# A change to a kernel

A Trainium2 kernel in raw Bass. Each change is traced through the code before it is run; then its result is given, and at the end why.

## The inputs

From the reference program:

~~~python
kernel_name = 'mk_gnn_ffn_d4_gnn_r16_ae2ca6'
~~~

The reference program's inputs, by name, type and shape:

~~~text
x: float32 [3125, 256]
src: int32 [100000]
dst: int32 [100000]
edge_attr_2: float32 [100000, 2]
edge_attr_3: float32 [100000, 3]
edge_weight: float32 [100000]
L0_gnn_W: float32 [256, 256]
L0_gnn_b: float32 [256]
L0_gnn_W1: float32 [256, 256]
L0_gnn_b1: float32 [256]
L0_gnn_W2: float32 [256, 256]
L0_gnn_b2: float32 [256]
L0_ffn_router_w: float32 [8, 256]
L0_ffn_w1: float32 [8, 256, 256]
L0_ffn_b1: float32 [8, 256]
L0_ffn_w2: float32 [8, 256, 256]
L0_ffn_b2: float32 [8, 256]
L1_gnn_W_forward: float32 [64, 256]
L1_gnn_W_reverse: float32 [64, 256]
L1_gnn_attn_forward: float32 [1, 4, 64]
L1_ffn_Wr: float32 [256, 8]
L1_ffn_br: float32 [8]
L1_ffn_ln_g: float32 [8, 256]
L1_ffn_ln_b: float32 [8, 256]
L1_ffn_W1: float32 [8, 256, 1024]
L1_ffn_b1: float32 [8, 1024]
L1_ffn_W2: float32 [8, 1024, 256]
L1_ffn_b2: float32 [8, 256]
L2_gnn_W: float32 [256, 256]
L2_gnn_a_src: float32 [8, 32]
L2_gnn_a_dst: float32 [8, 32]
L2_gnn_edge_W: float32 [256, 3]
L2_gnn_edge_b: float32 [256]
L2_gnn_bias: float32 [256]
L2_ffn_Wg: float32 [8, 256]
L2_ffn_bg: float32 [8]
L2_ffn_W1: float32 [8, 1024, 256]
L2_ffn_b1: float32 [8, 1024]
L2_ffn_W2: float32 [8, 256, 1024]
L2_ffn_b2: float32 [8, 256]
L3_gnn_W: float32 [3, 256, 256]
L3_gnn_b: float32 [3, 256]
L3_ffn_gate_w: float32 [256, 8]
L3_ffn_gate_b: float32 [8]
L3_ffn_w1: float32 [8, 256, 1024]
L3_ffn_b1: float32 [8, 1024]
L3_ffn_w2: float32 [8, 1024, 256]
L3_ffn_b2: float32 [8, 256]
~~~

## The kernel

This version passes the check below. Parts that the changes do not touch are left out, as marked.

~~~python
import math
from contextlib import ExitStack
import numpy as np
import concourse.bass as bass
from concourse import mybir
F32 = mybir.dt.float32
BF16 = mybir.dt.bfloat16
I32 = mybir.dt.int32
ALU = mybir.AluOpType
ACT = mybir.ActivationFunctionType
AX = mybir.AxisListType
P = 128
# ... lines 13 to 19 left out
U = 16
# ... lines 21 to 31 left out
UN = 5
# ... lines 33 to 41 left out
TOK = 512
# ... lines 43 to 77 left out
def cols(t, start, count):
    return t[:, bass.ds(start, count)]
# ... lines 80 to 122 left out
def rank_edges(nc, S, o, beside=None):
# ... lines 124 to 247 left out
    rank_edges(nc, S, by_dst, beside=by_src)
    degrees(nc, S, beside=by_dst)
# ... lines 250 to 257 left out
def degrees(nc, S, beside):
# ... lines 259 to 262 left out
    with Phase(nc, "degree") as ph:
# ... lines 264 to 266 left out
        with nc.Block() as block:
# ... lines 268 to 274 left out
            def _(dve):
# ... lines 276 to 300 left out
                dve.sem_inc(s_deg, 1)
# ... lines 302 to 311 left out
            def _(pe):
                pe.sem_inc(s_mm, 4)
# ... lines 314 to 343 left out
def pipeline(eng, *stages, as_given=False):
    stages = stages if as_given else sorted(stages, key=lambda s: -s[0])
    for b in range(U):
        for lag, stage in stages:
            if b >= lag:
                stage(0, b - lag)
    with eng.Fori(1, LOOPS) as i:
        for b in range(U):
            for lag, stage in stages:
                stage(i if b >= lag else i - 1, (b - lag) % U)
    for b in range(max(lag for lag, _ in stages)):
        for lag, stage in stages:
            if b < lag:
                stage(LOOPS - 1, U + b - lag)
def buffers(region):
    at = [0]
    def take(count, width, dtype=F32):
        words = count * width * (2 if dtype == BF16 else 4) // 4
        v = region[:, at[0]:at[0] + words]
        at[0] += words
        assert at[0] <= region.shape[-1]
        if dtype != F32:
            v = v.bitcast(dtype)
        return v.rearrange("p (b n) -> p b n", b=count)
    return take
# ... lines 369 to 375 left out
def aggregate(nc, S, label, rec, width, ends, weighted):
# ... lines 377 to 380 left out
    with Phase(nc, label) as ph:
# ... lines 382 to 384 left out
        s_hot, s_mm, s_acc = ph.sem("one_hot"), ph.sem("tiles_multiplied"), ph.sem("tiles_added")
        with nc.Block() as block:
# ... lines 387 to 390 left out
            def _(dve):
                def one_hot(i, b):
# ... lines 393 to 405 left out
                dve.sem_inc(s_acc, 1)
                pipeline(dve, (0, one_hot), (3, add))
            @block.tensor
            def _(pe):
                pe.sem_inc(s_mm, U)
# ... lines 411 to 416 left out
def score_edges(nc, S):
    take = buffers(S.T)
    G, IB = take(U, 8), take(1, U)[:, 0, :].bitcast(I32)
    half = U // 2
    tmp = [take(half, 4) for _ in range(4)]
    C3 = view3(S.C, 8)
    rec = view3(S.rec_d, RW)
    with Phase(nc, "l1score") as ph:
# ... lines 425 to 428 left out
        with nc.Block() as block:
            @block.gpsimd
            def _(pool):
                pool.sem_inc(s_done, U)
# ... lines 433 to 451 left out
    with Phase(nc, "l1softmax") as ph:
        s_dve, s_top, s_all, s_neg, s_exp = (ph.sem(n) for n in ("vector_step", "partition_maxima", "maxima", "negated", "exponentials"))
# ... lines 454 to 464 left out
                dve.tensor_scalar(neg, allmax, -1.0, None, ALU.mult).then_inc(s_neg, 1)
                dve.memset(C3[:, :, 4:5], 1.0)
                dve.memset(C3[:, :, 5:8], 0.0)
            @block.gpsimd
            def _(pool):
                pool.wait_ge(s_top, 1)
                pool.partition_all_reduce(allmax, top, P, S.RMAX).then_inc(s_all, 1)
            @block.scalar
            def _(act):
                act.wait_ge(s_neg, 1)
                for h in range(HEADS1):
                    act.activation(C3[:, :, h:h + 1], C3[:, :, h:h + 1], ACT.Exp, bias=neg[:, h:h + 1]).then_inc(s_exp, 1)
                act.wait_ge(s_exp, HEADS1)
def attend_edges(nc, S):
    clear_accumulator(nc, S)
    take = buffers(S.T)
    G, IB = take(U, P), take(1, U)[:, 0, :].bitcast(I32)
    hot, m0, m, R = take(8, P), take(8, F1), take(4, F1), take(8, AW)
    rec, C3 = S.rec_d, view3(S.C, 8)
    with Phase(nc, "l1attend") as ph:
        s_rows, gathered = S.rows_gathered, S.gathered
        S.gathered += LOOPS * 16
        s_index = ph.sem("indices_copied")
        s_fwd, s_msg, s_ready, s_mm, s_acc = (ph.sem(n) for n in (
            "forward_scaled", "message", "rows_weighted", "tiles_multiplied", "tiles_added"))
        with nc.Block() as block:
            @block.gpsimd
            def _(pool):
                gather(pool, S, rec, RW, S.rows128, G, IB, s_rows, s_msg, s_index)
            @block.scalar
            def _(act):
                with act.Fori(0, LOOPS) as i:
                    for b in range(U):
                        t = i * U + b
                        act.wait_ge(s_rows[b], gathered + i * 16 + 16)
                        act.wait_ge(s_mm, t + U - 7)
                        act.copy(R[:, b % 8, D:AW], cols(S.C, t * 8, 8))
                        act.activation(m0[:, b % 8, :], G[:, b, 0:F1], ACT.Copy,
                                       scale=word(rec, RW, t, 2)).then_inc(s_fwd, 1)
            @block.vector
            def _(dve):
                def one_hot(i, b):
                    dve.tensor_scalar(hot[:, b % 8, :], S.iota, word(rec, RW, i * U + b, 1), None, ALU.is_equal)
                def message(i, b):
                    t = i * U + b
                    dve.wait_ge(s_fwd, t + 1)
                    dve.scalar_tensor_tensor(m[:, b % 4, :], G[:, b, F1:2 * F1], word(rec, RW, t, 3), m0[:, b % 8, :],
                                             ALU.mult, ALU.add).then_inc(s_msg, 1)
                def weigh(i, b):
                    t = i * U + b
                    dve.wait_ge(s_msg, t + U + 1)
                    p = C3[:, bass.ds(t, 1), 0:4].rearrange("p a h -> p (a h)").unsqueeze(2)
                    dve.tensor_tensor(R[:, b % 8, 0:D].rearrange("p (h f) -> p h f", h=HEADS1),
                                      spread(m[:, b % 4, :].unsqueeze(1), [P, HEADS1, F1]),
                                      spread(p, [P, HEADS1, F1]), ALU.mult).then_inc(s_ready, 1)
                def add(i, b):
                    if b % 2 == 0:
                        return
                    t = i * U + b
                    dve.wait_ge(s_mm, t + U + 1)
                    n = node_tile(nc, dve, S.ends_d, t)
                    a = S.A[:, bass.ds(n * AW, AW)]
                    dve.wait_ge(s_acc, i * (U // 2) + b // 2 + 1)
                    dve.tensor_tensor(a, a, S.ps[:, b // 2 % 4, 0:AW], ALU.add).then_inc(s_acc, 1)
                dve.sem_inc(s_acc, 1)
                dve.sem_inc(s_msg, U)
                pipeline(dve, (0, one_hot), (1, message), (2, weigh), (5, add))
            @block.tensor
            def _(pe):
                pe.sem_inc(s_mm, U)
                with pe.Fori(0, LOOPS) as i:
                    for b in range(U):
                        t = i * U + b
                        pe.wait_ge(s_ready, t + 1)
                        pe.matmul(S.ps[:, b // 2 % 4, 0:AW], hot[:, b % 8, :], R[:, b % 8, :],
                                  start=(b % 2 == 0), stop=(b % 2 == 1)).then_inc(s_mm, 1)
def edge_logits(nc, S):
    take = buffers(S.T)
    G, IB = take(U, 8), take(1, U)[:, 0, :].bitcast(I32)
    hot, hotT, enc, prod = take(4, P, BF16), take(2, P), take(2, D), take(2, D)
# ... lines 545 to 551 stand in the diff
    sel = take(8, P, BF16)[0:8]
    idb = take(1, P, BF16)[:, 0, :]
    EW = take(1, GROUP * D, BF16)[0:parts, 0, :]
    left = S.A[0:parts, 0:GROUP * D]
    some = S.A[0:parts, GROUP * D:2 * GROUP * D].bitcast(BF16)[:, 0:GROUP * D]
    pick = S.A[0:parts, 2 * GROUP * D:2 * GROUP * D + 3]
    a_parts = S.A[:, 0:NT // GROUP * 3 * words // 2].bitcast(BF16).rearrange("p (g n) -> p g n", n=3 * words)
    a_left = S.C[:, 0:NT * 4]
    hotp = lambda j: S.ps[:, j, 0:P // 2].bitcast(BF16)
    attp = lambda j: S.ps[0:parts, j, P:P + P // 2].bitcast(BF16)
    negb = take(1, 2)[:, 0, 0:1]
    rec, C, M, ps = S.rec_d, S.C, S.M, S.ps
    with Phase(nc, "l2logits") as ph:
        s_rows, gathered = S.rows_gathered, S.gathered
        S.gathered += LOOPS * 16
        s_index = ph.sem("indices_copied")
        s_c, s_w, s_split, s_used, s_pm = (ph.sem(n) for n in (
            "constants", "edge_weights", "weights_split", "maxima", "pair_maxima"))
        s_away = ph.sem("row_distance")
        s_hot, s_att, s_tr, s_hotT = (ph.sem(n) for n in ("one_hot", "attributes", "transposed", "one_hot_T"))
        s_dst, s_enc, s_relu = (ph.sem(n) for n in ("dst_rows", "encoded", "encoded_relu"))
        s_prod, s_dots, s_sum, s_al = (ph.sem(n) for n in ("product", "dots", "dots_and_src", "logits"))
        s_alT, s_alTs, s_spread, s_tm, s_store = (ph.sem(n) for n in (
            "logits_T", "logits_T_copied", "logits_spread", "tile_maxima", "logits_stored"))
        with nc.Block() as block:
            @block.sync
            def _(sp):
                for q in range(6):
                    sp.dma_start(left[q * words:(q + 1) * words, :], S.in_edge_w).then_inc(s_w, 16)
                sp.dma_start(pick, S.in_pick).then_inc(s_w, 16)
                sp.wait_ge(s_w, 112)
            @block.gpsimd
            def _(pool):
                pool.sem_inc(s_sum, U)
                gather(pool, S, rec, RW, S.rows8, G, IB, s_rows, s_sum, s_index)
            @block.vector
            def _(dve):
                dve.sem_inc(s_used, 1)
                dve.memset(M, -BIG).then_inc(s_c, 1)
                dve.memset(negb, -BIG).then_inc(s_c, 1)
                dve.tensor_copy(idb, S.ident).then_inc(s_c, 1)
                dve.tensor_copy(sel, spread(S.ident[0:8, 0:8].unsqueeze(2), [8, 8, P])).then_inc(s_c, 1)
                dve.wait_ge(s_c, 4)
                dve.wait_ge(s_w, 112)
                st = Steps(dve, s_split)
                st.then(dve.memset(EW, 0.0))
                for n in range(3):
                    st.then(dve.tensor_copy(some, left))
                    st.then(dve.tensor_tensor(left, left, some, ALU.subtract))
                    st.then(dve.scalar_tensor_tensor(EW, some, pick[:, n:n + 1], EW, ALU.mult, ALU.add))
                of = view3(rec, RW)[:, :, 4:8].rearrange("p (g b) w -> p g b w", b=GROUP)
                a4 = view3(a_left, 4).rearrange("p (g b) w -> p g b w", b=GROUP)
                for n in range(3):
                    part = a_parts[:, :, n * words:(n + 1) * words].rearrange("p g (b w) -> p g b w", w=4)
                    st.then(dve.tensor_copy(part, of if n == 0 else a4))
                    if n < 2:
                        st.then(dve.tensor_tensor(a4, of if n == 0 else a4, part, ALU.subtract))
                def product(i, b):
                    t, j = i * U + b, b % 2
                    dve.wait_ge(s_dst, t + 1)
                    dve.wait_ge(s_relu, t + 3)
                    dve.tensor_tensor(prod[:, j, :], ps[:, 2 + j, 0:D], enc[:, j, :], ALU.mult).then_inc(s_prod, 1)
                def ends_sum(i, b):
# ... lines 615 to 621 stand in the diff
                    t, j = i * U + b, b % 2
# ... lines 623 to 629 stand in the diff
                    dve.tensor_reduce(tm[:, j, :], ps[:, 4 + 2 * j:6 + 2 * j, :].rearrange("p k (h n) -> p (k h) n", h=4),
                                      AX.X, ALU.max).then_inc(s_tm, 1)
                def pair_maxima(i, b):
                    if b % 2 == 1:
                        dve.wait_ge(s_tm, i * U + b + 3)
                        dve.tensor_tensor(pm, tm[:, 0, :], tm[:, 1, :], ALU.max).then_inc(s_pm, 1)
                def maxima(i, b):
                    if b % 2 == 1:
                        pair = i * (U // 2) + b // 2
                        n = node_tile(nc, dve, S.ends_d, i * U + b)
                        v = cols(M, n * 8, 8)
                        dve.wait_ge(s_pm, pair + 1)
# ... lines 642 to 648 stand in the diff
                pe.wait_ge(s_c, 4)
                pe.wait_ge(s_split, 15)
                def transposes(i, b):
                    t, j = i * U + b, b % 2
                    pe.wait_ge(s_hot, t + 1)
                    pe.wait_ge(s_relu, t + 1)
                    last = pe.transpose(hotp(j), hot[:, b % 4, :], idb)
                    if b % GROUP == 0:
                        pe.wait_ge(s_att, i * (U // GROUP) + b // GROUP + 1)
                        last = pe.transpose(attp(j), att[:, b // GROUP % 2, :], idb)
                    last.then_inc(s_tr, 1)
                pair_node = [None]
                def rows(i, b):
                    t, j = i * U + b, b % 2
                    pe.wait_ge(s_hotT, t + 1)
                    pe.matmul(ps[:, j, 2 * P:2 * P + D], attT[0:parts, b // GROUP % 2, :],
                              EW[:, b % GROUP * D:(b % GROUP + 1) * D],
                              start=True, stop=True).then_inc(s_enc, 1)
# ... lines 667 to 679 stand in the diff
                    for k in range(2):
                        pe.matmul(ps[:, 4 + 2 * j + k, :], idb, spread(pen[:, b % 8, :].unsqueeze(1), [P, 4, P]),
                                  start=True, stop=False)
                    for h in range(HEADS2):
# ... lines 684 to 693 stand in the diff
                def attributes(i, b):
                    if b % GROUP == 0:
                        g = b // GROUP % 2
                        of = a_parts[:, bass.ds(i * (U // GROUP) + b // GROUP, 1), :].rearrange("p a n -> p (a n)")
                        at = 0
                        for n in (3, 2, 1):
                            last = act.copy(att[:, g, at:at + n * words], of[:, 0:n * words])
                            at += n * words
                        last.then_inc(s_att, 1)
                def copies(i, b):
                    t, j = i * U + b, b % 2
                    act.wait_ge(s_tr, t + 1)
                    if b % GROUP == 0:
                        act.copy(attT[0:parts, b // GROUP % 2, :], attp(j))
                    act.activation(pen[:, b % 8, :], hotp(j), ACT.Identity, bias=negb, scale=BIG)
                    act.copy(hotT[:, j, :], hotp(j)).then_inc(s_hotT, 1)
# ... lines 710 to 721 stand in the diff
                def one_hot(i, b):
# ... lines 723 to 729 stand in the diff
        with nc.Block() as block:
            @block.vector
            def _(dve):
                st = Steps(dve, s_dve)
                tmp = S.T[:, 0:NT * 4]
                for part in (C[:, 0:NT * 4], C[:, NT * 4:NT * 8], M):
                    v = tmp[:, 0:part.shape[-1]]
                    st.then(dve.tensor_scalar(v, part, 0.2, None, ALU.mult))
                    st.then(dve.tensor_tensor(part, part, v, ALU.max))
                for n in range(3):
                    part = S.Mb[:, n * NB * HEADS2:(n + 1) * NB * HEADS2]
                    st.then(dve.tensor_copy(part, M))
                    st.then(dve.tensor_tensor(M, M, part, ALU.subtract))
def attend_nodes(nc, S):
    clear_accumulator(nc, S)
    take = buffers(S.T)
    G, IB = take(U, D), take(1, U)[:, 0, :].bitcast(I32)
    take = buffers(S.H)
    hot, hotb, hotT, z, R = take(U, P), take(4, P, BF16), take(4, P, BF16), take(2, 8), take(8, AW)
    idb = take(1, P, BF16)[:, 0, :]
    hotp = lambda j: S.ps[:, j, 0:P // 2].bitcast(BF16)
    rec, C, ps = S.rec_d, S.C, S.ps
    with Phase(nc, "l2attend") as ph:
        s_rows, gathered = S.rows_gathered, S.gathered
        S.gathered += LOOPS * 16
        s_index, s_c, s_half = ph.sem("indices_copied"), ph.sem("constants"), ph.sem("one_hot_bf16")
        s_hot, s_tr, s_hotT, s_m, s_z, s_ex, s_R, s_mm, s_acc = (ph.sem(n) for n in (
            "one_hot", "transposed", "one_hot_T", "maxima", "shifted", "exponentials", "rows_weighted",
            "tiles_multiplied", "tiles_added"))
        with nc.Block() as block:
            @block.gpsimd
            def _(pool):
                gather(pool, S, rec, RW, S.rows256, G, IB, s_rows, s_R, s_index)
            @block.vector
            def _(dve):
                dve.tensor_copy(idb, S.ident).then_inc(s_c, 1)
                def one_hot(i, b):
                    dve.tensor_scalar(hot[:, b, :], S.iota, word(rec, RW, i * U + b, 1), None,
                                      ALU.is_equal).then_inc(s_hot, 1)
                def shift(i, b):
                    t, j = i * U + b, b % 2
                    dve.wait_ge(s_m, t + 1)
                    dve.tensor_tensor(z[:, j, :], cols(C, t * 8, 8), ps[:, 2 + j, 0:8],
                                      ALU.subtract).then_inc(s_z, 1)
                def weigh(i, b):
                    t, j = i * U + b, b % 2
                    dve.wait_ge(s_ex, t + 1)
                    dve.wait_ge(s_rows[b], gathered + i * 16 + 16)
                    dve.tensor_tensor(R[:, b % 8, 0:D].rearrange("p (h f) -> p h f", h=HEADS2),
                                      G[:, b, :].rearrange("p (h f) -> p h f", h=HEADS2),
                                      spread(R[:, b % 8, D:AW].unsqueeze(2), [P, HEADS2, F2]),
                                      ALU.mult).then_inc(s_R, 1)
                def add(i, b):
                    if b % 2 == 0:
                        return
                    t = i * U + b
                    dve.wait_ge(s_mm, t + 1)
                    n = node_tile(nc, dve, S.ends_d, t)
                    a = S.A[:, bass.ds(n * AW, AW)]
                    dve.wait_ge(s_acc, i * (U // 2) + b // 2 + 1)
                    dve.tensor_tensor(a, a, ps[:, 4 + b // 2 % 4, 0:AW], ALU.add).then_inc(s_acc, 1)
                dve.sem_inc(s_acc, 1)
                dve.sem_inc(s_R, U)
                dve.sem_inc(s_z, 2)
                pipeline(dve, (0, one_hot), (5, shift), (6, weigh), (9, add))
            @block.tensor
            def _(pe):
                pe.wait_ge(s_c, 1)
                def transposes(i, b):
                    t, j = i * U + b, b % 2
                    pe.wait_ge(s_half, t + 1)
                    pe.transpose(hotp(j), hotb[:, b % 4, :], idb).then_inc(s_tr, 1)
                pair_node = [None]
                def maxima(i, b):
                    t, j = i * U + b, b % 2
                    pe.wait_ge(s_hotT, t + 1)
                    pe.wait_ge(s_z, t + 1)
                    if b % 2 == 0:
                        pair_node[0] = node_tile(nc, pe, S.ends_d, t)
                    n = pair_node[0]
# ... lines 810 to 818 left out
                pipeline(pe, (2, transposes), (4, maxima), (7, products))
            @block.scalar
            def _(act):
                def in_bf16(i, b):
                    act.wait_ge(s_hot, i * U + b + 1)
                    act.copy(hotb[:, b % 4, :], hot[:, b, :]).then_inc(s_half, 1)
                def copies(i, b):
                    t, j = i * U + b, b % 2
                    act.wait_ge(s_tr, t + 1)
                    act.copy(hotT[:, b % 4, :], hotp(j)).then_inc(s_hotT, 1)
# ... lines 829 to 832 left out
                pipeline(act, (1, in_bf16), (2, copies), (5, exps))
def layer_stats(nc, S, label, again=False):
# ... lines 835 to 868 left out
def project(nc, S, label, scratch, prepare, prepare_steps, width, weights, finish, finish_steps,
            stores=(), keep=None, loads=(), out_width=AW):
    take = buffers(scratch)
    rows, rowsT, out = take(UN, D), take(UN, D), take(UN, out_width)
    ps = S.ps
    tr = lambda j: ps[:, j % 3, 0:D]
    pr = lambda j: ps[:, 3 + j, 0:width]
    with Phase(nc, label) as ph:
        s_load = ph.sem("weights_loaded")
        s_rows, s_tr, s_rowsT, s_prod, s_out, s_fin, s_prep = (ph.sem(n) for n in (
            "rows_ready", "transposed", "transposed_copied", "multiplied", "finished", "finish_step", "prepare_step"))
        s_kept = ph.sem("kept")
        s_store = [ph.sem(f"stored_{j}") for j in range(UN)]
        with nc.Block() as block:
            @block.sync
            def _(sp):
# ... lines 885 to 888 left out
                if stores:
                    for j in range(UN):
                        sp.sem_inc(s_store[j], 1)
                    with sp.Fori(0, NB // UN) as i:
                        for j in range(UN):
                            t = i * UN + j
                            sp.wait_ge(s_out, t + UN + 1)
                            for c0, c1, dram in stores:
                                sp.dma_start(dram[bass.ds(t * P, P), :], out[:, j, c0:c1]).then_inc(s_store[j], 16)
                    for j in range(UN):
                        sp.wait_ge(s_store[j], 1 + 16 * len(stores) * (NB // UN))
            @block.vector
            def _(dve):
# ... lines 902 to 904 left out
                dve.sem_inc(s_out, UN)
                with dve.Fori(0, NB // UN) as i:
                    prep.at(i * (prepare_steps * UN))
                    fin.at(i * (finish_steps * UN))
                    for j in range(UN):
                        dve.wait_ge(s_tr, i * UN + j + 1)
                        prepare(dve, i * UN + j, rows[:, j, :], prep).then_inc(s_rows, 1)
                    assert prep.n == prepare_steps * UN, (label, prep.n)
                    for j in range(UN):
                        dve.wait_ge(s_prod, i * UN + j + UN + 1)
                        if stores:
                            dve.wait_ge(s_store[j], i * (16 * len(stores)) + 1)
# ... lines 917 to 919 left out
            def _(pe):
                if loads:
                    pe.wait_ge(s_load, 16 * len(loads))
                pe.sem_inc(s_tr, UN)
                pe.sem_inc(s_prod, UN)
                with pe.Fori(0, NB // UN) as i:
                    for j in range(UN):
                        pe.wait_ge(s_rows, i * UN + j + 1)
                        pe.wait_ge(s_rowsT, i * UN + j + UN - 1)
                        for k in range(KD):
                            last = pe.transpose(tr(j)[:, k * P:(k + 1) * P], rows[:, j, k * P:(k + 1) * P], S.ident)
                        last.then_inc(s_tr, 1)
                    for j in range(UN):
# ... lines 933 to 937 left out
                        last.then_inc(s_prod, 1)
            @block.scalar
            def _(act):
                act.sem_inc(s_rowsT, UN)
                with act.Fori(0, NB // UN) as i:
                    for j in range(UN):
                        act.wait_ge(s_tr, i * UN + j + UN + 1)
                        act.wait_ge(s_prod, i * UN + j + 1)
                        if keep is not None:
                            act.wait_ge(s_kept, i * UN + j + 1)
                        act.copy(rowsT[:, j, :], tr(j)).then_inc(s_rowsT, 1)
            @block.gpsimd
            def _(pool):
                if keep is not None:
                    pool.sem_inc(s_kept, UN)
# ... lines 953 to 958 left out
def normalised(S, factor):
    def prepare(dve, t, rows, step):
        return dve.tensor_scalar(rows, cols(S.X, t * D, D), cols(S.mean, t, 1), cols(factor, t, 1),
                                 ALU.subtract, ALU.mult)
    return prepare
def moe_prepare(nc, S, layer, residual=False):
# ... lines 965 to 969 left out
    def prepare(dve, t, rows, step):
        if again:
            step.then(plain(dve, t, rows, step))
            return dve.tensor_scalar(rows, rows, cols(S.rstd2, t, 1), None, ALU.mult)
        if residual:
            step.then(plain(dve, t, rows, step))
            return dve.tensor_tensor(cols(S.X, t * D, D), cols(S.X, t * D, D), rows, ALU.add)
        return plain(dve, t, rows, step)
    def finish(dve, t, product, out, step):
        if again:
            return dve.scalar_tensor_tensor(cols(S.logits, t * EXPERTS, EXPERTS), product, cols(S.inv2, t, 1), bias,
                                            ALU.mult, ALU.add)
        if bias is not None:
            return dve.tensor_tensor(cols(S.logits, t * EXPERTS, EXPERTS), product, bias, ALU.add)
        return dve.tensor_copy(cols(S.logits, t * EXPERTS, EXPERTS), product)
    project(nc, S, f"{layer}router", S.A, prepare, int(again or residual), EXPERTS, wr, finish, 0,
            keep=S.T, out_width=8)
def route(nc, S, layer):
    n = NB * EXPERTS
    take = buffers(S.H)
    flat = lambda: take(1, n)[:, 0, :]
    small = lambda: take(1, NB)[:, 0, :]
# ... lines 992 to 994 left out
    count, upto, owner = take(1, EXPERTS)[:, 0, :], take(1, EXPERTS)[:, 0, :], take(1, 32)[:, 0, 0:tiles]
    counti = take(1, EXPERTS)[:, 0, :].bitcast(I32)
    e3 = lambda ap: view3(ap, EXPERTS)
    wide = lambda ap: spread(ap.unsqueeze(2), [P, NB, EXPERTS])
    with Phase(nc, f"{layer}route") as ph:
        s_dve, s_exp, s_in, s_chosen, s_count = (ph.sem(x) for x in ("vector_step", "exponentials", "shifted", "chosen", "counts"))
        with nc.Block() as block:
            @block.vector
            def _(dve):
# ... lines 1004 to 1017 left out
                def places():
                    dve.sem_inc(s_chosen, 1)
# ... lines 1020 to 1042 left out
                def rows(c, onehot):
# ... lines 1044 to 1054 left out
                if layer == "L3":
# ... lines 1056 to 1061 left out
                    rows(0, first)
# ... lines 1063 to 1065 left out
                if layer != "L0":
                    op(members, first, second, ALU.add)
                    places()
                    rows(0, first)
                    rows(1, second)
# ... lines 1071 to 1103 left out
def place_tokens(nc, S, layer):
    with Phase(nc, f"{layer}tokens") as ph:
        s_rows, s_step = ph.sem("rows_normalised"), ph.sem("once_normalised")
        with nc.Block() as block:
            @block.vector
            def _(dve):
                with dve.Fori(0, NB) as t:
                    rows = cols(S.T, t * D, D)
                    last = dve.tensor_scalar(rows, cols(S.X, t * D, D), cols(S.mean, t, 1), cols(S.rstd, t, 1),
                                             ALU.subtract, ALU.mult)
                    if layer == "L1":
                        last.then_inc(s_step, 1)
                        dve.wait_ge(s_step, t + 1)
                        last = dve.tensor_scalar(rows, rows, cols(S.rstd2, t, 1), None, ALU.mult)
# ... lines 1118 to 1162 left out
def dispatched_experts(nc, S, layer, hidden, func, w1, w2, b2):
# ... lines 1164 to 1172 left out
    ps = S.ps
    rows = lambda table, g: table[bass.ds(g * TOK, TOK), :].rearrange("(p n) d -> p (n d)", p=P)
    with Phase(nc, f"{layer}tiles") as ph:
        s_w = [ph.sem(f"weights_and_tokens_{q}") for q in range(2)]
        s_store = [ph.sem(f"outputs_stored_{q}") for q in range(2)]
        s_tr, s_xT, s_h, s_hT, s_y, s_yb = (ph.sem(x) for x in (
            "tokens_transposed", "tokens_T", "hidden", "hidden_T", "outputs", "biased"))
        with nc.Block() as block:
            @block.sync
            def _(sp):
                def load(g, q):
                    e = owner(nc, S, sp, g)
                    sp.dma_start(X[q], rows(S.tokens, g)).then_inc(s_w[q], 16)
# ... lines 1186 to 1188 left out
                for q in range(2):
                    sp.sem_inc(s_store[q], 16)
                    load(q, q)
                with sp.Fori(1, tiles // 2) as i:
                    for q in range(2):
                        sp.wait_ge(s_yb, (i * 2 + q) * SUB)
                        sp.dma_start(rows(S.outputs, i * 2 + q - 2), Y[q]).then_inc(s_store[q], 16)
                        load(i * 2 + q, q)
                for q in range(2):
                    sp.wait_ge(s_yb, (tiles + q) * SUB)
                    sp.dma_start(rows(S.outputs, tiles - 2 + q), Y[q]).then_inc(s_store[q], 16)
                for q in range(2):
                    sp.wait_ge(s_store[q], 16 + 16 * (tiles // 2))
            @block.tensor
            def _(pe):
                pe.sem_inc(s_y, 1)
                def transposes(i, q):
                    pe.wait_ge(s_w[q], i * 64 + 64)
                    for k in range(KD):
                        for n in range(SUB):
                            last = pe.transpose(ps[:, 6 + k, n * P:(n + 1) * P], X[q][:, n * D + k * P:n * D + (k + 1) * P], S.ident)
# ... lines 1210 to 1235 left out
            def _(act):
                act.sem_inc(s_hT, 2)
# ... lines 1238 to 1247 left out
            def _(dve):
                dve.sem_inc(s_yb, SUB)
# ... lines 1250 to 1260 left out
                def tile(i, q, final):
# ... lines 1262 to 1265 left out
                    dve.wait_ge(s_store[q], i * 16 + 16)
# ... lines 1267 to 1275 left out
def experts(nc, S, layer, hidden, func, w1, w2, b2, target, beside):
# ... lines 1277 to 1285 left out
    ps = S.ps
    per_expert = CHUNKS * CT
    with Phase(nc, f"{layer}experts") as ph:
# ... lines 1289 to 1291 left out
        with nc.Block() as block:
# ... lines 1293 to 1308 left out
            def _(pe):
                pe.sem_inc(s_h, 1)
                pe.sem_inc(s_y, 1)
# ... lines 1312 to 1336 left out
            def _(act):
                act.sem_inc(s_hT, 2)
# ... lines 1339 to 1350 left out
            def _(dve):
                dve.sem_inc(s_yb, 2)
                dve.sem_inc(s_add, 1)
# ... lines 1354 to 1378 left out
def build(nc, a, out):
# ... lines 1380 to 1382 left out
    S.tokens, S.outputs = dram("tokens", (TOK * max(TILES.values()), D)), dram("outputs", (TOK * max(TILES.values()), D))
    S.sorted_d = dram("edges_by_destination", (P * NT + EC, RW))
    S.sorted_s = dram("edges_by_source", (P * NT + EC, 4))
    S.rows256 = dram("node_rows_256", (NP, D))
    S.rows128 = dram("node_rows_128", (NP, P))
    S.rows8 = dram("node_rows_8", (NP, 8))
    S.in_ends, S.raw_d, S.raw_s, S.in_edge_w, S.in_pick = a["ends"], a["records_d"], a["records_s"], a["edge_w"], a["pick"]
    with ExitStack() as ctx:
        def sb(name, width, dtype=F32, parts=P):
            return ctx.enter_context(nc.sbuf_tensor(name, [parts, width], dtype))[:, :]
        S.X, S.H, S.T = sb("X", NB * D), sb("H", NB * AW), sb("T", KD * NP)
        S.A, S.CW, S.rec_d = sb("A", NB * AW), sb("CW", 8192), sb("rec_d", NT * RW)
        S.rec_s, S.C = S.CW[:, 0:NT * 4], S.CW[:, 0:NT * 8]
        S.ends_d, S.ends_s = sb("ends_d", NT, I32, 1), sb("ends_s", NT, I32, 1)
        S.slots, S.weights, S.owners = sb("slots", 2 * NB, I32), sb("weights", 2 * NB), sb("owners", 32, I32, 1)
        S.stage, S.slots_d = sb("stage", UP * (RW + 1)), sb("slots_d", EC)
        S.scrap, S.Mb = sb("scrap", 1), sb("Mb", 3 * NB * HEADS2, BF16)
        S.PRM, S.M = sb("PRM", PARAMS), sb("M", NB * HEADS2)
        S.iota, S.ident, S.before, S.ones = sb("iota", P), sb("ident", P), sb("before", P), sb("ones", P)
        S.logits, S.comb = sb("logits", NB * EXPERTS), sb("comb", NB * EXPERTS)
        (S.mean, S.rstd, S.rstd2, S.inv2, S.dinv, S.out_deg, S.out_norm, S.in_norm, S.both) = (
            sb(name, NB) for name in ("mean", "rstd", "rstd2", "inv2", "dinv", "out_deg", "out_norm", "in_norm", "both"))
        S.ps = ctx.enter_context(nc.psum_tensor("ps", [P, 8, 512], F32))[:, :, :]
        S.rows_gathered = [ctx.enter_context(nc.semaphore(f"rows_gathered_{b}")) for b in range(U)]
        S.gathered, S.stored_so_far = 0, [0] * UP
        S.records_stored = [ctx.enter_context(nc.semaphore(f"records_stored_{b}")) for b in range(UP)]
        S.tokens_moved = [ctx.enter_context(nc.semaphore(f"tokens_moved_{b}")) for b in range(2 * UN)]
        S.moved = [0] * (2 * UN)
        program(nc, S, a, out)
def start(nc, S, a):
    numbers, own = S.A[:, 0:P].bitcast(I32), S.A[:, P:P + 1].bitcast(I32)
    ownf = S.A[:, P + 1:P + 2]
    with Phase(nc, "start") as ph:
        s_zero, s_zeros = ph.sem("zeros_made"), ph.sem("zeros_stored")
        s_load, s_iota, s_dve = ph.sem("loaded"), ph.sem("numbers"), ph.sem("vector_step")
        with nc.Block() as block:
# ... lines 1419 to 1433 left out
            def _(dve):
# ... lines 1435 to 1440 left out
                st.then(dve.tensor_scalar(S.ident, S.iota, ownf, None, ALU.is_equal))
# ... lines 1442 to 1444 left out
def first_graph(nc, S, a):
    layer_stats(nc, S, "L0gstats")
    W = S.A[:, 4000:4000 + KD * D].rearrange("p (k n) -> p k n", k=KD)
    def scaled(dve, t, product, out, step):
        step.then(dve.tensor_scalar(out[:, 0:D], product, cols(S.dinv, t, 1), None, ALU.mult))
# ... lines 1450 to 1455 left out
    def gathered(dve, t, rows, step):
        step.then(dve.tensor_tensor(rows, cols(S.A, t * AW, D), cols(S.H, t * AW, D), ALU.add))
        return dve.scalar_tensor_tensor(rows, rows, cols(S.dinv, t, 1), b, ALU.mult, ALU.add)
    def relu(dve, t, product, out, step):
        step.then(dve.tensor_tensor(out[:, 0:D], product, b1, ALU.add))
        return dve.tensor_scalar(cols(S.H, t * AW, D), out[:, 0:D], 0.0, None, ALU.max)
    project(nc, S, "L0mlp1", S.T, gathered, 1, D, W, relu, 1,
            loads=[(W, chunked(a["L0_W1"])), (b, a["rows"][:, 0:D]), (b1, a["rows"][:, D:2 * D])])
    def again(dve, t, rows, step):
        return dve.tensor_copy(rows, cols(S.H, t * AW, D))
    project(nc, S, "L0mlp2", S.T, again, 0, D, W, added(S, b), 1,
            loads=[(W, chunked(a["L0_W2"])), (b, a["rows"][:, 2 * D:3 * D])])
def added(S, bias):
    def finish(dve, t, product, out, step):
        step.then(dve.tensor_tensor(out[:, 0:D], product, bias, ALU.add))
# ... lines 1471 to 1497 left out
def second_graph(nc, S, a):
# ... lines 1499 to 1506 left out
    def copied(dve, t, product, out, step):
        return dve.tensor_copy(out[:, 0:width], product)
# ... lines 1509 to 1527 left out
def normalise_heads(nc, S, label, heads, guard, bias=None):
# ... lines 1529 to 1555 left out
def third_graph(nc, S, a):
# ... lines 1557 to 1564 left out
    def copied(dve, t, product, out, step):
        step.then(dve.tensor_copy(out[:, 0:width], product))
# ... lines 1567 to 1571 left out
    normalise_heads(nc, S, "L2out", HEADS2, ALU.max, a["rows"][:, 3 * D:4 * D])
def fourth_graph(nc, S, a):
    layer_stats(nc, S, "L3gstats")
    with Phase(nc, "L3in") as ph:
        s_dve, s_rows, s_store = ph.sem("vector_step"), ph.sem("rows"), ph.sem("stored")
        with nc.Block() as block:
            @block.vector
            def _(dve):
                Steps(dve, s_dve).then(dve.tensor_tensor(S.both, S.rstd, S.out_norm, ALU.mult))
                with dve.Fori(0, NB) as t:
                    dve.tensor_scalar(cols(S.H, t * D, D), cols(S.X, t * D, D), cols(S.mean, t, 1), cols(S.both, t, 1),
                                      ALU.subtract, ALU.mult).then_inc(s_rows, 1)
            @block.sync
            def _(sp):
                sp.wait_ge(s_rows, NB)
                sp.dma_start(S.rows256.rearrange("(t p) n -> p t n", p=P), view3(S.H[:, 0:NB * D], D)).then_inc(s_store, 16)
                sp.wait_ge(s_store, 16)
    W = S.T[:, 4000:4000 + KD * D].rearrange("p (k n) -> p k n", k=KD)
    b = S.T[:, 4600:4600 + D]
    def gathered(dve, t, rows, step):
        return dve.tensor_scalar(rows, cols(S.A, t * AW, D), cols(S.in_norm, t, 1), None, ALU.mult)
    def relu(dve, t, product, out, step):
        step.then(dve.tensor_tensor(out[:, 0:D], product, b, ALU.add))
        return dve.tensor_scalar(out[:, 0:D], out[:, 0:D], 0.0, cols(S.out_norm, t, 1), ALU.max, ALU.mult)
    for hop in range(3):
        aggregate(nc, S, f"L3edges{hop}", S.rec_d, RW, S.ends_d, False)
        last = hop == 2
        project(nc, S, f"L3hop{hop}", S.T, gathered, 0, D, W, added(S, b) if last else relu, 1,
                stores=[] if last else [(0, D, S.rows256)],
                loads=[(W, chunked(a["L3_W"][hop * D:(hop + 1) * D, :])), (b, a["rows"][:, (4 + hop) * D:(5 + hop) * D])])
# ... lines 1602 to 1654 left out
def layout(v):
# ... lines 1656 to 1675 left out
    a["rows"] = rows_on_all(np.concatenate([f32("L0_gnn_b"), f32("L0_gnn_b1"), f32("L0_gnn_b2"), f32("L2_gnn_bias"), f32("L3_gnn_b").reshape(-1)]))
# ... lines 1677 to 1706 left out
~~~

## The check

Each version is built for the chip and then run in the instruction-level simulator with its race detector on. The run must end, and the outputs must be finite and agree with the reference within bounds. A version can fail by a data race, a semaphore race, a deadlock, NaN or inf, wrong values, a read of memory that it has not written, or a refusal by the build. The simulator fills memory that was never written with NaN and refuses most reads of bytes that still belong to an earlier tile.

## Change 1, to the kernel above

~~~diff
--- before.py
+++ after.py
@@ -545,7 +545,7 @@
     words = 4 * GROUP
     parts = 6 * words
     att, attT = take(2, parts, BF16), take(2, P, BF16)
-    dots, both, al, tm = take(2, 8), take(2, 8), take(2, 8), take(2, 8)
+    dots, both, al, tm = take(2, 8), take(2, 8), take(4, 8), take(2, 8)
     pm = take(1, 8)[:, 0, :]
     away = take(2, P, BF16)
     alT, pen = take(2, P, BF16), take(8, P, BF16)
@@ -615,7 +615,7 @@
                     dve.wait_ge(s_rows[b], gathered + i * 16 + 16)
                     dve.tensor_tensor(both[:, b % 2, :], G[:, b, :], ps[:, 2 + b % 2, D:AW], ALU.add).then_inc(s_sum, 1)
                 def reduce_product(i, b):
-                    dve.wait_ge(s_prod, i * U + b + 1)
+                    dve.wait_ge(s_prod, i * U + b + 3)
                     dve.tensor_reduce(dots[:, b % 2, :], prod[:, b % 2, :].rearrange("p (h f) -> p h f", h=HEADS2),
                                       AX.X, ALU.add).then_inc(s_dots, 1)
                 def logits(i, b):
@@ -623,7 +623,7 @@
                     dve.wait_ge(s_dots, t + 1)
                     dve.wait_ge(s_sum, t + U + 1)
                     dve.wait_ge(s_store, t + 1)
-                    dve.tensor_tensor(al[:, j, :], dots[:, j, :], both[:, j, :], ALU.add).then_inc(s_al, 1)
+                    dve.tensor_tensor(al[:, b % 4, :], dots[:, j, :], both[:, j, :], ALU.add).then_inc(s_al, 1)
                 def tile_maxima(i, b):
                     t, j = i * U + b, b % 2
                     dve.wait_ge(s_spread, t + 1)
@@ -642,7 +642,8 @@
                         dve.wait_ge(s_used, pair + 1)
                         dve.tensor_tensor(v, v, pm, ALU.max).then_inc(s_used, 1)
                 dve.sem_inc(s_tm, 2)
-                pipeline(dve, (6, tile_maxima), (3, product), (3, ends_sum), (6, pair_maxima), (3, reduce_product), (6, maxima),
+                dve.sem_inc(s_prod, 2)
+                pipeline(dve, (7, tile_maxima), (3, product), (3, ends_sum), (7, pair_maxima), (3, reduce_product), (7, maxima),
                          (3, logits), as_given=True)
             @block.tensor
             def _(pe):
@@ -667,13 +668,14 @@
                     if b % 2 == 0:
                         pair_node[0] = node_tile(nc, pe, S.ends_d, t)
                     n = pair_node[0]
+                    pe.wait_ge(s_sum, t + U - 1)
                     pe.matmul(ps[:, 2 + j, 0:AW], hotT[:, j, :], S.H[:, bass.ds(n * AW, AW)],
                               start=True, stop=True).then_inc(s_dst, 1)
                 def turn_logits(i, b):
                     t, j = i * U + b, b % 2
                     pe.wait_ge(s_al, t + 1)
                     pe.wait_ge(s_tm, t + 1)
-                    pe.transpose(ps[0:8, 4 + 2 * j, 0:P], al[:, j, :], S.ident).then_inc(s_alT, 1)
+                    pe.transpose(ps[0:8, 4 + 2 * j, 0:P], al[:, b % 4, :], S.ident).then_inc(s_alT, 1)
                 def spread_logits(i, b):
                     t, j = i * U + b, b % 2
                     pe.wait_ge(s_alTs, t + 1)
@@ -684,10 +686,10 @@
                         last = pe.matmul(ps[:, 4 + 2 * j + h // 4, (h % 4) * P:(h % 4 + 1) * P], sel[:, h, :],
                                          alT[0:8, j, :], start=False, stop=(h % 4 == 3))
                     last.then_inc(s_spread, 1)
-                pipeline(pe, (1, transposes), (2, rows), (4, turn_logits), (5, spread_logits))
+                pipeline(pe, (1, transposes), (2, rows), (5, turn_logits), (6, spread_logits))
             @block.scalar
             def _(act):
-                act.sem_inc(s_store, 2)
+                act.sem_inc(s_store, 4)
                 act.sem_inc(s_relu, 2)
                 act.wait_ge(s_c, 4)
                 act.wait_ge(s_split, 15)
@@ -710,12 +712,13 @@
                 def relu(i, b):
                     t, j = i * U + b, b % 2
                     act.wait_ge(s_enc, t + 1)
+                    act.wait_ge(s_prod, t + 1)
                     act.activation(enc[:, j, :], ps[:, j, 2 * P:2 * P + D], ACT.Relu).then_inc(s_relu, 1)
                 def store(i, b):
                     t, j = i * U + b, b % 2
                     act.wait_ge(s_alT, t + 1)
                     act.copy(alT[0:8, j, :], ps[0:8, 4 + 2 * j, 0:P]).then_inc(s_alTs, 1)
-                    act.copy(cols(C, t * 8, 8), al[:, j, :]).then_inc(s_store, 1)
+                    act.copy(cols(C, t * 8, 8), al[:, b % 4, :]).then_inc(s_store, 1)
                 def distance(i, b):
                     act.activation(away[:, b % 2, :], S.iota, ACT.Abs, scale=-1.0,
                                    bias=word(rec, RW, i * U + b, 1)).then_inc(s_away, 1)
@@ -723,7 +726,7 @@
                     act.wait_ge(s_away, i * U + b + 1)
                     act.activation(hot[:, b % 4, :], away[:, b % 2, :], ACT.Relu, scale=-1.0,
                                    bias=S.ones[:, 0:1]).then_inc(s_hot, 1)
-                pipeline(act, (4, store), (2, relu), (0, distance), (1, copies), (0, attributes), (0, one_hot),
+                pipeline(act, (5, store), (2, relu), (0, distance), (1, copies), (0, attributes), (0, one_hot),
                          as_given=True)
     with Phase(nc, "l2leaky") as ph:
         s_dve = ph.sem("vector_step")
~~~

### Trace

1. The hunks, in order.
 - `al` goes from `take(2, 8)` to `take(4, 8)` in S.T.
 - `reduce_product` waits s_prod at t+3 instead of t+1.
 - `logits` writes al[b % 4].
 - DVE presets s_prod by 2; `tile_maxima`, `pair_maxima` and `maxima` move from lag 6 to 7.
 - PE `rows` gains a wait on s_sum >= t+U-1 before its write to PSUM bank 2+j.
 - `turn_logits` reads al[b % 4]; PE lags go 4→5 (turn) and 5→6 (spread).
 - ACT presets s_store by 4 instead of 2.
 - `relu` gains a wait on s_prod >= t+1 before writing enc[j].
 - `store` reads al[b % 4] and moves to lag 5.

2. Space and indices. `al` grows by 16 words (64 bytes per partition). With `attp` fitting 128 partitions at 24·GROUP, GROUP is at most 5; D is at most 256 because `2 * P + D` fits a 512-word bank. The takes from S.T then come to about 4000 words at most, while another phase slices S.T at 4600 and beyond. Space closes. Every al user indexes by b % 4; U = 16 is a multiple of 4, so slot t % 4 is the same in Python and loop trips.

3. Slot reuse of al. `logits(t)` waits `s_store, t + 1`. With preset 4, that needs t-3 stores, so store(t-4) has finished. For t=3 the wait is 4, met by the preset; for t=4 it is 5, met after store(0). For t=20 it needs 17 stores, hence store(16), the last user of slot 0. Does PE still read slot t-4? `store` waits `s_alT, t + 1`, set when the transpose of that tile completed, so both readers are behind the same wait. Reuse holds.

4. s_prod arithmetic. The preset 2 plus t+1 products gives t+3, which is what `reduce_product(t)` asks, so prod[j] is read only after its own write. `relu(t)` asks t+1, which is product(t-2): t=0 and t=1 pass on the preset, t=2 needs product(0), t=17 needs product(15). product(t-2) is the last reader of enc[j], so the write to enc is ordered. No other printed wait uses s_prod.

5. What did the old lags order silently? `pipeline` sorts PE stages by descending lag, so old trip T ran spread(T-5), turn(T-4), rows(T-2), transposes(T-1). turn(T-4) waited for logits(T-4), which for rows t=T-2 is logits(t-2). That covered bank 2+j and, later in the chain, enc. The new order has turn(T-5), whose wait on s_al gives only logits(t-3), so bank 2+j would lose that cover.
 The added line is `pe.wait_ge(s_sum, t + U - 1)`. Pool gives 16, each `ends_sum` one; t+15 means t-1 sums, that is ends_sum(t-2). At t=2 it is 17: ends_sum(0) done. At t=18 it is 33: ends_sum(16) done.

6. Is product(t-2), which also reads bank 2+j, covered by a wait on ends_sum(t-2)? The DVE order in a trip is product then ends_sum at the same lag. The Trainium skill describes the VectorE queue as strict FIFO, with the next op not starting until the pipe drains; its caveat concerns a following op reading stale data, not a read that is left behind. The product's reads are finished when ends_sum completes. The passing code leans on the same order in `attend_edges`, where `one_hot` carries no increment and only `weigh` signals PE; here the hazard is the milder write-after-read.

7. Can the s_sum wait be met by mixed increments? Pool issues its 16 before the gather, and ends_sum waits for `s_rows[b]` from that gather, so the DVE increments come after the preset. For t=0 and 1 the preset alone satisfies 15 and 16; from there each value has one DVE increment behind it. s_store and s_prod are each incremented by one engine only. No ambiguity.

8. PSUM banks 4 to 7. turn(t) writes bank 4+2j after `s_tm >= t+1`; preset 2 makes that tile_maxima(t-2), the last reader of both banks. spread(t) waits s_alTs(t), after store's copy out of the bank. store(t) writes alT[j] after s_alT(t), so after turn(t), so after tile_maxima(t-2) and spread(t-2). All close with the longer lags.

9. Banks 0 and 1, hotT, pen, hot. transposes(t) waits relu(t-2), the last ACT reader of bank j; copies(t-2) is earlier on ACT. hotT[j] is rewritten by copies(t) after s_tr(t); rows(t-2) was issued at PE trip t, before transposes(t) at t+1, and the skill says matmuls complete in program order. pen[t % 8] is rewritten after s_tr(t), at PE trip t+1, where spread(t-5) is already issued; spread(t-8), three trips older, is done. The extra lag is paid out of spare slots.

10. tm and pm. tile_maxima(t) runs in trip t+7; pair_maxima(t) follows in the same trip for odd t, waiting t+3 (all t+1 maxima). tm[0] of tile 2 is written in trip 9, after pair_maxima(1) in trip 8. `maxima` waits s_pm. Parity is tested on the tile's b, not the trip, so the odd lag 7 changes nothing. The epilogue runs 7 trips, below U.

11. Deadlock. At DVE trip T: tile_maxima(T-7) needs spread from PE trip T-1; product(T-3) needs rows and relu from trip T-1; logits(T-3) needs store(T-7), ACT trip T-2. PE trip T-1: spread(T-7) needs ACT trip T-2; turn(T-6) needs logits from DVE T-3 and tile_maxima(T-8), first in DVE T-1, needing PE T-2; rows(T-3) needs ends_sum(T-5), DVE T-2. ACT trip T-1: store and relu need PE T-1, relu also product(T-5), DVE T-2. Those same-trip edges run DVE head to PE to ACT, and everything else points backwards. No cycle. In the prologue, rows(0) and rows(1) run on presets.

12. Weighing. New operands keep their engines and memories. The riskiest new access is the rows(t) write into bank 2+j, now one tile ahead of what turn's s_al wait covers; `pe.wait_ge(s_sum, t + U - 1)` closes it with the DVE order. The enc rewrite is closed by the relu wait. No fault was found; the gather's own waits are left out but untouched. The forecast is a pass.

Verdict before the run: it passes the check (chance of passing: 90 in 100).

### Result

The version passed the check.

## Why change 1 passed

A near version failed with a data race:

~~~text
RaceCondition: Single-core race (core 0)
WRITE(T) without proper synchronization with prior op READ(T) which is DVE instruction #8906, but this WRITE is only synchronized with DVE instructions through #8905.
Prior Instruction I-9692 : DVE TensorTensor wait:S[l2logits_encoded_relu]>=3 out=[dt.float32@T_set+1168:[[6400, 128], [1, 256]]] in=[dt.float32@ps_set+1024:[[4096, 128], [1, 256]], dt.float32@T_set+656:[[6400, 128], [1, 256]]] op=AluOpType.mult  update:S[l2logits_product]++1
[cut]
~~~

From that version to this one:

~~~diff
--- before.py
+++ after.py
@@ -616,5 +616,5 @@
                     dve.tensor_tensor(both[:, b % 2, :], G[:, b, :], ps[:, 2 + b % 2, D:AW], ALU.add).then_inc(s_sum, 1)
                 def reduce_product(i, b):
-                    dve.wait_ge(s_prod, i * U + b + 1)
+                    dve.wait_ge(s_prod, i * U + b + 3)
                     dve.tensor_reduce(dots[:, b % 2, :], prod[:, b % 2, :].rearrange("p (h f) -> p h f", h=HEADS2),
                                       AX.X, ALU.add).then_inc(s_dots, 1)
@@ -643,4 +643,5 @@
                         dve.tensor_tensor(v, v, pm, ALU.max).then_inc(s_used, 1)
                 dve.sem_inc(s_tm, 2)
+                dve.sem_inc(s_prod, 2)
                 pipeline(dve, (7, tile_maxima), (3, product), (3, ends_sum), (7, pair_maxima), (3, reduce_product), (7, maxima),
                          (3, logits), as_given=True)
@@ -712,4 +713,5 @@
                     t, j = i * U + b, b % 2
                     act.wait_ge(s_enc, t + 1)
+                    act.wait_ge(s_prod, t + 1)
                     act.activation(enc[:, j, :], ps[:, j, 2 * P:2 * P + D], ACT.Relu).then_inc(s_relu, 1)
                 def store(i, b):
~~~

It could most easily break at `enc`, two slots, which `relu` on ACT rewrites while `product` on DVE may still read the older tile. Before the change, PE trip order ran `turn_logits` of t-2 ahead of `rows` of t; its wait on `s_al` covered `product(t-2)`. With lag 5, that wait covers only tile t-3.

The new `pe.wait_ge(s_sum, t + U - 1)` does not replace that for `enc`: it stands after the matmul that does `.then_inc(s_enc, 1)`, so `relu(t)` can pass it by. It protects bank 2+j only. `act.wait_ge(s_prod, t + 1)` closes `enc`: with preset 2 it needs t-1 products, the last being `product(t-2)`.

The near version lacks that wait. Its message names the product waiting for `encoded_relu` >= 3, so t = 0, reading T+656. The takes before `enc` total 128+16+256+256 = 656, so this is `enc[:, 0, :]`. The writer is cut off; likely it is `relu(2)`. The `reduce_product` wait at +3 only matches the preset. The rule, that a slot's rewrite must be ordered after its last read, is in the message; the missing order is in the code.

The trace in hindsight. The forecast was right. Step 4 decided it: "product(t-2) is the last reader of enc[j], so the write to enc is ordered"; step 5 found the old cover that was lost. Step 6 overstates the Trainium skill's page "VectorE: DVE Perf Modes" with "the next op not starting until the pipe drains": the page adds that a next op that is not held starts earlier. The strict FIFO it also cites is not stated on that page; it stands on the skill's page "PSUM — Partial Sum Buffer". The remaining counts hold, including 17 and 33 for `s_sum` and `product(15)` for t=17. The pass settles that the checker accepts `ends_sum` as covering the product's read of bank 2+j, and that no cycle exists; it settles neither for the chip. Step 7 rests partly on the left-out body of `gather`.

To carry over. When a pipeline stage's lag grows, list every buffer that its wait protected for other stages through engine order, and check that each replacement wait stands before the increment which releases that buffer's next writer, or on that writer's own engine before its write.
